# A change to a kernel

A Trainium2 kernel in Tile for eight cores. Each change is traced through the code before it is run; then its result is given, and at the end why.

## The inputs

From the reference program:

~~~python
kernel_name = 'mk_adj_resnorm_d1_adj_r2_a13a8f'
_drawn_inputs = setup_float32
def setup_float32(seed: int=0):
    np.random.seed(seed)
    _w = jnp.asarray
    def _rec_inputs():
        import jax
        import jax.numpy as jnp
        _gk = jax.random.key(0)
        x = -0.0001538 + 1 * jax.random.normal(jax.random.fold_in(_gk, 1), (128, 128, 384), jnp.float32)
        _a = jax.random.bernoulli(jax.random.fold_in(_gk, 2), 0.0625, (128, 128, 128))
        _a = jnp.logical_or(_a, jnp.swapaxes(_a, -1, -2))
        _a = jnp.logical_or(_a, jnp.eye(128, dtype=bool))
        _af = _a.astype(jnp.float32)
        _af = _af * jax.random.uniform(jax.random.fold_in(_gk, 3), (128, 128, 128), jnp.float32, 0.05, 4.42607)
        adj = _af
        return (x, adj)
    x, adj = _rec_inputs()
    def _L0_gnn_setup():
        import jax, jax.numpy as jnp
        import numpy as np
        NUM_HEADS = 12
        HIDDEN = 384
        HEAD = HIDDEN // NUM_HEADS
        SCALE = HIDDEN ** (-0.5)
        key = jax.random.key(0)
        ks = jax.random.split(key, 8)
        B, N = (16, 256)
        std = HIDDEN ** (-0.5)
        return {'x': jax.random.normal(ks[0], (B, N, HIDDEN), dtype=jnp.float32), 'encoding_bias': jax.random.normal(ks[1], (B, N, N), dtype=jnp.float32), 'Wq': jax.random.normal(ks[2], (HIDDEN, HIDDEN), dtype=jnp.float32) * std, 'Wk': jax.random.normal(ks[3], (HIDDEN, HIDDEN), dtype=jnp.float32) * std, 'Wv': jax.random.normal(ks[4], (HIDDEN, HIDDEN), dtype=jnp.float32) * std, 'bv': jax.random.normal(ks[5], (HIDDEN,), dtype=jnp.float32) * 0.01, 'Wo': jax.random.normal(ks[6], (HIDDEN, HIDDEN), dtype=jnp.float32) * std, 'bo': jax.random.normal(ks[7], (HIDDEN,), dtype=jnp.float32) * 0.01}
    _L0_gnn_all = _L0_gnn_setup()
    _L0_gnn_in = {k: v for k, v in _L0_gnn_all.items() if k in ('Wq', 'Wk', 'Wv', 'bv', 'Wo', 'bo')}
    del _L0_gnn_all
    return {'x': x, 'adj': adj, 'L0_gnn_Wq': _L0_gnn_in['Wq'], 'L0_gnn_Wk': _L0_gnn_in['Wk'], 'L0_gnn_Wv': _L0_gnn_in['Wv'], 'L0_gnn_bv': _L0_gnn_in['bv'], 'L0_gnn_Wo': _L0_gnn_in['Wo'], 'L0_gnn_bo': _L0_gnn_in['bo']}
def setup_float32(seed=0):
    import zlib
    import numpy as np
    out = dict(_drawn_inputs(seed))
    spreads = {}
    factors = {'L0_gnn_bv': 5.273, 'L0_gnn_bo': 5.82}
    for name, (base, spread) in spreads.items():
        noise = np.random.default_rng([zlib.crc32(name.encode()), seed]).standard_normal(out[name].shape)
        drawn = base * np.exp(spread * noise) if base else spread * noise
        out[name] = jnp.asarray(drawn.astype(out[name].dtype))
    for name, factor in factors.items():
        out[name] = (out[name] * factor).astype(out[name].dtype)
    return out
def setup_inputs():
    return {k: jnp.asarray(v).astype(jnp.bfloat16) for k, v in setup_float32(0).items()}
~~~

## The kernel

This version passes the check below.

~~~python
from contextlib import ExitStack
from concourse import bass, mybir
from concourse.libnrt import (
    PhysicalAddress,
    get_dma_mask_from_physical,
    logical_to_physical_core_id,
)
from concourse.masks import make_identity
BF = mybir.dt.bfloat16
F32 = mybir.dt.float32
ACT = mybir.ActivationFunctionType
ALU = mybir.AluOpType
ENG = mybir.EngineType
NB = 16
GROUPS = (1, 2, 4, 4, 4, 1)
BUFS = 3
GMAX = max(GROUPS)
NG = len(GROUPS)
START = [sum(GROUPS[:g]) for g in range(NG)]
WHERE = [(g, i) for g in range(NG) for i in range(GROUPS[g])]
H = 12
D = 32
C = 384
N = 128
SCALE = C ** (-0.5)
EPS = 1e-5
CHUNKS = [(1, 0, 128)] * 15 + [(1, 0, 64), (0, 64, 128)]
ARMS = 256
WARM = 22
def input_shard_spec():
    return {}
def _send_plan(arm):
    node = arm.node_id_4 if hasattr(arm, "node_id_4") else arm.pa.node_id
    first = arm.logical - arm.logical % 8
    rank = arm.logical % 8
    src = arm.pa.phys
    dst = logical_to_physical_core_id(first, node & 1, trn_type="TRN2")
    return rank, PhysicalAddress.from_phys(dst), get_dma_mask_from_physical(src % 128, dst)
PRIO = dict(
    xt=-2.69, xe=-3.05, ea=-5.49, qk=-1.75, qe=5.17, pv=0.77,
    ve=5.01, S=-3.12, exp=5.46, P=0.87, PV=-3.88, on=-1.27,
    pt=1.5, ot=1.91, po=-1.9, y=-7.51, sq=12.92, rs=-10.21,
    ln=1.92, xc=-0.72,
)
SPREAD = 1.55
def _prio(key):
    c = key[0]
    if c not in PRIO:
        return {"q": -12.0, "k": -11.0, "v": -3.0, "o": -1.5}.get(key[1] if len(key) > 1 else "", -1.0)
    if c in ("xt", "xe", "ea", "qk", "qe", "pv", "ve"):
        g = key[1]
        if g == 0:
            return -10 + 0.1 * PRIO[c]
        n = GROUPS[g]
        if c in ("xt", "xe", "ea"):
            i = 0.4 * key[2] / n
        elif c in ("qk", "qe"):
            i = 0.4 + 0.4 * ((3 if key[2] == "k" else 0) + key[3]) / 6
        else:
            i = 0.8 + 0.25 * key[2]
        return START[g] + SPREAD * (i - 1) * n + PRIO[c]
    return key[1] + PRIO[c]
class Sched:
    LAT = 0.2
    COLD = 5.6
    LOOK = 0.0
    SLOTS = {"m": 4, "s": 1}
    def __init__(self):
        self.ops, self.end, self.eng_of = {}, {}, {}
    def load(self, key, when):
        self.end[key] = when
        self.eng_of[key] = "-"
    def op(self, key, engs, fn, deps, alloc=(), frees=()):
        self.ops[key] = (engs, fn, deps, _prio(key), list(alloc), list(frees), len(self.ops))
    def run(self):
        readers = {}
        for key, o in self.ops.items():
            for f in o[5]:
                readers.setdefault(f, []).append(key)
        free = {"P": 0.0, "A": 0.0, "D": 0.0, "G": 0.0}
        hist = {"m": [], "s": []}
        left = dict(self.ops)
        out = []
        while left:
            cands = {}
            for key, (engs, fn, deps, prio, alloc, frees, idx) in left.items():
                if any(d not in self.end for d in deps):
                    continue
                slot, ok = 0.0, True
                need = {}
                for pool in alloc:
                    need[pool] = need.get(pool, 0) + 1
                for pool, n in need.items():
                    h = hist[pool]
                    for j in range(n):
                        pos = len(h) + j - self.SLOTS[pool]
                        if pos >= 0:
                            for r in readers[h[pos]]:
                                if r not in self.end:
                                    ok = False
                                else:
                                    slot = max(slot, self.end[r] + self.LAT)
                if not ok:
                    continue
                best = None
                for e, cst in engs.items():
                    t = max(free[e], slot)
                    for d in deps:
                        t = max(t, self.end[d] + (0.0 if self.eng_of[d] == e else self.LAT))
                    if best is None or t + cst < best[0] + best[2]:
                        best = (t, e, cst)
                cands[key] = (best, prio, idx)
            byeng = {}
            for key, (best, prio, idx) in cands.items():
                byeng.setdefault(best[1], []).append((best[0], prio, idx, key, best[2]))
            pick = None
            for e, lst in byeng.items():
                t0 = min(c[0] for c in lst)
                sel = min((c for c in lst if c[0] <= t0 + self.LOOK), key=lambda c: (c[1], c[2]))
                if pick is None or sel[0] < pick[1][0]:
                    pick = (e, sel)
            if pick is None:
                raise RuntimeError("no schedule")
            e, (t, prio, idx, key, cst) = pick
            o = left.pop(key)
            if e == "P" and t < self.COLD:
                cst *= 1.6
            free[e] = t + cst
            self.end[key] = t + cst
            self.eng_of[key] = e
            n = len(o[4])
            for j, pool in enumerate(o[4]):
                hist[pool].append(key if n == 1 else key + (j,))
            out.append((t, len(out), key, e, o[1]))
        out.sort(key=lambda r: (r[0], r[1]))
        self.makespan = max(self.end.values())
        return [(key, e, fn) for _, _, key, e, fn in out]
def kernel(tc, ins, outs):
    nc = tc.nc
    x, adj, out = ins["x"], ins["adj"], outs[0]
    pid = nc.sync.partition_id()
    with ExitStack() as st:
        cst = st.enter_context(tc.sbuf_pool(name="cst", bufs=1))
        ldx = st.enter_context(tc.sbuf_pool(name="ldx", bufs=1))
        grp = st.enter_context(tc.sbuf_pool(name="grp", bufs=BUFS))
        wk = st.enter_context(tc.sbuf_pool(name="wk", bufs=2))
        ps_s = st.enter_context(tc.psum_pool(name="ps_s", bufs=1))
        ps_m = st.enter_context(tc.psum_pool(name="ps_m", bufs=4))
        w_nat = {}
        for nm in ("q", "k", "v", "o"):
            w_nat[nm] = cst.tile([128, 3, C], BF, name="wn_" + nm)
        xs = [ldx.tile([128, GROUPS[g], C], BF, name=f"x{g}") for g in range(NG)]
        ads = [ldx.tile([128, GROUPS[g], N], BF, name=f"a{g}") for g in range(NG)]
        def load_w(eng, nm, key):
            eng.dma_start(out=w_nat[nm][:], in_=ins[key][:, :].rearrange("(a p) c -> p a c", p=128))
        def load_g(g):
            nc.sync.dma_start(
                out=xs[g][:], in_=x[bass.ds(pid * NB + START[g], GROUPS[g]), :, :].rearrange("b n c -> n b c")
            )
            nc.sync.dma_start(
                out=ads[g][:], in_=adj[bass.ds(pid * NB + START[g], GROUPS[g]), :, :].rearrange("b n c -> n b c")
            )
        load_w(nc.scalar, "q", "L0_gnn_Wq")
        load_g(0)
        load_w(nc.scalar, "k", "L0_gnn_Wk")
        load_w(nc.sync, "v", "L0_gnn_Wv")
        load_w(nc.sync, "o", "L0_gnn_Wo")
        bv = cst.tile([128, 3], BF, name="bv")
        bo = cst.tile([1, C], BF, name="bo")
        nc.sync.dma_start(out=bv[:], in_=ins["L0_gnn_bv"].rearrange("(a p) -> p a", p=128))
        nc.sync.dma_start(out=bo[:], in_=ins["L0_gnn_bo"].rearrange("(o c) -> o c", o=1))
        for g in range(1, NG):
            load_g(g)
        ident = cst.tile([128, 128], BF, name="ident")
        make_identity(nc, ident[:])
        ones1 = cst.tile([1, 128], BF, name="ones1")
        nc.vector.memset(ones1[:], 1.0)
        mhalf = cst.tile([128, 1], F32, name="mhalf")
        nc.vector.memset(mhalf[:], -0.5)
        every = cst.tile([128, 8, NB, C], BF, name="every")
        c0 = cst.tile([128, C], F32, name="c0")
        warm = cst.tile([128, 128], BF, name="warm")
        nc.vector.memset(warm[:], 0.0)
        wT = {nm: cst.tile([128, 3, C], BF, name="wT_" + nm) for nm in "qkvo"}
        vaug = [cst.tile([128, GMAX, H, D + 1], BF, name=f"vaug{i}") for i in range(BUFS)]
        for t in vaug:
            nc.vector.memset(t[:, :, :, D], 1.0)
        rall = cst.tile([128, NB, H], F32, name="rall")
        xT, qT, kT, ea, hold = {}, {}, {}, {}, {}
        def copy(eng, dst, src):
            if eng == "A":
                nc.scalar.copy(dst, src)
            else:
                nc.vector.tensor_copy(dst, src)
        def ps(key, shape, dt):
            hold[key] = ps_m.tile(shape, dt, name="m_" + str(key[0]), tag="m")
            return hold[key]
        def cost_a(n):
            return 0.051 + n * 0.000833
        def cost_d(n):
            return 0.066 + n * 0.00104
        sch = Sched()
        def add_w(nm, when):
            sch.load(("w", nm), when)
            for kc in range(3):
                def tr(eng, kc=kc):
                    p = ps(("wt", nm, kc), [128, C], BF)
                    for oc in range(3):
                        nc.tensor.transpose(
                            p[:, oc * 128 : (oc + 1) * 128], w_nat[nm][:, oc, kc * 128 : (kc + 1) * 128], ident[:]
                        )
                def ev(eng, kc=kc):
                    copy(eng, wT[nm][:, kc, :], hold[("wt", nm, kc)][:])
                sch.op(("wt", nm, kc), {"P": 0.2}, tr, [("w", nm)], alloc=["m"])
                sch.op(("we", nm, kc), {"A": 0.37, "D": 0.27}, ev, [("wt", nm, kc)], frees=[("wt", nm, kc)])
        def all_w(nm):
            return [("we", nm, kc) for kc in range(3)]
        def add_c0(when):
            sch.load(("w", "b"), when)
            def mm(eng):
                pc = ps(("c0",), [128, C], F32)
                for c in range(3):
                    nc.tensor.matmul(
                        pc[:],
                        lhsT=bv[:, c : c + 1].to_broadcast([128, 128]),
                        rhs=wT["o"][:, c, :],
                        start=c == 0,
                        stop=False,
                    )
                nc.tensor.matmul(pc[:], lhsT=ones1[:], rhs=bo[:], start=False, stop=True)
            def ev(eng):
                copy(eng, c0[:], hold[("c0",)][:])
            sch.op(("c0",), {"P": 0.8}, mm, all_w("o") + [("w", "b")], alloc=["m"])
            sch.op(("c0e",), {"A": 0.37, "D": 0.47}, ev, [("c0",)], frees=[("c0",)])
        def add_group(g, when):
            n = GROUPS[g]
            sch.load(("x", g), when)
            sch.load(("ad", g), when + 0.2)
            done_g = [("S", b) for b in range(START[g - BUFS], START[g - BUFS + 1])] if g >= BUFS else []
            done_v = [("PV", b) for b in range(START[g - BUFS], START[g - BUFS + 1])] if g >= BUFS else []
            done_x = (
                [("pv", g - BUFS, i) for i in range(GROUPS[g - BUFS])]
                + [("qk", g - BUFS, nm, oc) for nm in "qk" for oc in range(3)]
                if g >= BUFS
                else []
            )
            done_e = [("P", b) for b in range(START[g - BUFS], START[g - BUFS + 1])] if g >= BUFS else []
            xe = []
            for b0 in range(0, n, 2):
                nb = min(2, n - b0)
                def tr(eng, b0=b0, nb=nb):
                    if g not in xT:
                        xT[g] = grp.tile([128, 3, GMAX * N], BF, name="xT")
                        ea[g] = grp.tile([128, GMAX, N], BF, name="ea")
                    p = ps(("xt", g, b0), [128, 2, 4, 128], BF)
                    for i in range(nb):
                        for kc in range(3):
                            nc.tensor.transpose(
                                p[:, i, kc, :], xs[g][:, b0 + i, kc * 128 : (kc + 1) * 128], ident[:]
                            )
                        nc.tensor.transpose(p[:, i, 3, :], ads[g][:, b0 + i, :], ident[:])
                sch.op(("xt", g, b0), {"P": 0.265 * nb}, tr, [("x", g), ("ad", g)] + done_x + done_e, alloc=["m"])
                for i in range(nb):
                    def ev(eng, b0=b0, i=i):
                        b = b0 + i
                        copy(eng, xT[g][:, :, b * N : (b + 1) * N], hold[("xt", g, b0)][:, i, 0:3, :])
                    sch.op(("xe", g, b0 + i), {"A": 0.37, "D": 0.27}, ev, [("xt", g, b0)], frees=[("xt", g, b0)])
                    xe.append(("xe", g, b0 + i))
                def eaf(eng, b0=b0, nb=nb):
                    nc.scalar.activation(ea[g][:, b0 : b0 + nb, :], hold[("xt", g, b0)][:, 0:nb, 3, :], ACT.Exp)
                sch.op(("ea", g, b0), {"A": 0.16 + 0.05 * nb}, eaf, [("xt", g, b0)], frees=[("xt", g, b0)])
            for nm in "qk":
                tab = qT if nm == "q" else kT
                for oc in range(3):
                    def mm(eng, nm=nm, oc=oc, tab=tab):
                        if g not in tab:
                            tab[g] = grp.tile([128, 3, GMAX * N], BF, name=nm + "T")
                        p = ps(("qk", g, nm, oc), [128, GMAX * N], F32)
                        for kc in range(3):
                            nc.tensor.matmul(
                                p[:, 0 : n * N],
                                lhsT=wT[nm][:, kc, oc * 128 : (oc + 1) * 128],
                                rhs=xT[g][:, kc, 0 : n * N],
                                start=kc == 0,
                                stop=kc == 2,
                            )
                    def ev(eng, nm=nm, oc=oc, tab=tab):
                        copy(eng, tab[g][:, oc, 0 : n * N], hold[("qk", g, nm, oc)][:, 0 : n * N])
                    key = ("qk", g, nm, oc)
                    sch.op(key, {"P": 0.198 * n}, mm, xe + all_w(nm) + done_g, alloc=["m"])
                    sch.op(
                        ("qe", g, nm, oc),
                        {"A": cost_a(n * N), "D": cost_d(n * N)},
                        ev,
                        [key],
                        frees=[key],
                    )
            for i in range(n):
                def mm(eng, i=i):
                    p = ps(("pv", g, i), [128, C], F32)
                    for kc in range(3):
                        nc.tensor.matmul(
                            p[:],
                            lhsT=xT[g][:, kc, i * N : (i + 1) * N],
                            rhs=wT["v"][:, kc, :],
                            start=kc == 0,
                            stop=kc == 2,
                        )
                def ev(eng, i=i):
                    copy(eng, vaug[g % BUFS][:, i, :, 0:D], hold[("pv", g, i)][:].rearrange("p (h d) -> p h d", d=D))
                key = ("pv", g, i)
                sch.op(key, {"P": 0.59}, mm, [("xe", g, i)] + all_w("v") + done_v, alloc=["m"])
                sch.op(("ve", g, i), {"A": 0.371, "D": 0.465}, ev, [key], frees=[key])
        sl, el, P, xc, onl, otl, yl, sml, rsl = {}, {}, {}, {}, {}, {}, {}, {}, {}
        def add_batch(b):
            g, i = WHERE[b]
            def f_s(eng):
                s = ps_s.tile([128, 4, 512], F32, name="s")
                for c in range(3):
                    for r in range(4):
                        nc.tensor.matmul(
                            s[:, r, c * 128 : (c + 1) * 128],
                            lhsT=kT[g][32 * r : 32 * r + 32, c, i * N : (i + 1) * N],
                            rhs=qT[g][32 * r : 32 * r + 32, c, i * N : (i + 1) * N],
                            start=True,
                            stop=True,
                            tile_position=(32 * r, 0),
                        )
                sl[b] = s
            def f_exp(eng):
                el[b] = wk.tile([128, 4, 3, N], BF, name="e")
                nc.scalar.activation(
                    el[b][:], sl[b][:, :, 0:384].rearrange("p r (c n) -> p r c n", c=3), ACT.Exp, scale=SCALE
                )
            def f_p(eng):
                P[b] = wk.tile([128, 4, 3, N], BF, name="p")
                nc.vector.tensor_tensor(
                    P[b][:].rearrange("p r c n -> p (r c) n"),
                    el[b][:].rearrange("p r c n -> p (r c) n"),
                    ea[g][:, i : i + 1, :].to_broadcast([128, 12, N]),
                    ALU.mult,
                )
            def f_pv(eng):
                o = ps(("o", b), [128, H, D + 1], F32)
                for h in range(H):
                    c, r = divmod(h, 4)
                    nc.tensor.matmul(
                        o[:, h, :], lhsT=P[b][:, r, c, :], rhs=vaug[g % BUFS][:, i, h, :], start=True, stop=True
                    )
            def f_on(eng):
                o = hold[("o", b)]
                nc.vector.reciprocal(rall[:, b, :], o[:, :, D])
                on = wk.tile([128, H, D], BF, name="on")
                nc.vector.tensor_tensor(
                    on[:], o[:, :, 0:D], rall[:, b, :].unsqueeze(2).to_broadcast([128, H, D]), ALU.mult
                )
                onl[b] = on
            def f_pt(eng):
                pt = ps(("pt", b), [128, C], BF)
                onf = onl[b][:].rearrange("p h d -> p (h d)")
                for c in range(3):
                    nc.tensor.transpose(pt[:, c * 128 : (c + 1) * 128], onf[:, c * 128 : (c + 1) * 128], ident[:])
            def f_ot(eng):
                otl[b] = wk.tile([128, 3, N], BF, name="oT")
                copy(eng, otl[b][:], hold[("pt", b)][:].rearrange("p (c n) -> p c n", c=3))
            def f_po(eng):
                po = ps(("po", b), [128, C], F32)
                for c in range(3):
                    nc.tensor.matmul(po[:], lhsT=otl[b][:, c, :], rhs=wT["o"][:, c, :], start=c == 0, stop=c == 2)
            def f_xc(eng):
                xc[b] = wk.tile([128, C], F32, name="xc", bufs=3)
                nc.gpsimd.tensor_tensor(xc[b][:], xs[g][:, i, :], c0[:], ALU.add)
            def f_y(eng):
                y = wk.tile([128, C], F32, name="y", bufs=3)
                sm = wk.tile([128, 4], F32, name="sm", bufs=3)
                nc.vector.scalar_tensor_tensor(
                    y[:], hold[("po", b)][:], 1.0, xc[b][:], ALU.mult, ALU.add, accum_out=sm[:, 0:1]
                )
                nc.vector.tensor_scalar(sm[:, 1:2], sm[:, 0:1], -1.0 / C, None, ALU.mult)
                yl[b], sml[b] = y, sm
            def f_sq(eng):
                junk = wk.tile([128, C], BF, name="junk")
                y, sm = yl[b], sml[b]
                if eng == "A":
                    nc.scalar.activation(junk[:], y[:], ACT.Square, bias=sm[:, 1:2], accum_out=sm[:, 2:3])
                else:
                    nc.vector.scalar_tensor_tensor(
                        junk[:], y[:], sm[:, 1:2], y[:], ALU.add, ALU.mult, accum_out=sm[:, 2:3]
                    )
            def f_rs(eng):
                sm = sml[b]
                nc.gpsimd.tensor_scalar(sm[:, 3:4], sm[:, 2:3], 1.0 / C, EPS, ALU.mult, ALU.add)
                rsl[b] = wk.tile([128, 1], F32, name="rs", bufs=3)
                nc.gpsimd.tensor_tensor(rsl[b][:], sm[:, 3:4], mhalf[:], ALU.pow)
            def f_ln(eng):
                e = nc.gpsimd if eng == "G" else nc.vector
                e.tensor_scalar(every[:, 0, b, :], yl[b][:], sml[b][:, 1:2], rsl[b][:], ALU.add, ALU.mult)
            def old(name, n=2):
                return [(name, b - n)] if b >= n else []
            nmd = [("qe", g, nm, oc) for nm in "qk" for oc in range(3)]
            sch.op(("S", b), {"P": 0.4}, f_s, nmd, alloc=["s"])
            sch.op(("exp", b), {"A": 1.33}, f_exp, [("S", b)] + old("P"), frees=[("S", b)])
            sch.op(("P", b), {"D": 0.87}, f_p, [("exp", b), ("ea", g, i - i % 2)] + old("PV"))
            sch.op(("PV", b), {"P": 0.5}, f_pv, [("P", b), ("ve", g, i)], alloc=["m"])
            sch.op(("on", b), {"D": 0.75}, f_on, [("PV", b)] + old("pt"), frees=[("PV", b)])
            sch.op(("pt", b), {"P": 0.2}, f_pt, [("on", b)], alloc=["m"])
            sch.op(("ot", b), {"A": 0.37, "D": 0.27}, f_ot, [("pt", b)] + old("po"), frees=[("pt", b)])
            sch.op(("po", b), {"P": 0.59}, f_po, [("ot", b)] + all_w("o"), alloc=["m"])
            sch.op(("xc", b), {"G": 0.9}, f_xc, [("c0e",)] + old("y", 3))
            sch.op(("y", b), {"D": 0.67}, f_y, [("po", b), ("xc", b)] + old("ln", 3), frees=[("po", b)])
            sch.op(("sq", b), {"A": 0.6, "D": 0.6}, f_sq, [("y", b)])
            sch.op(("rs", b), {"G": 0.8}, f_rs, [("sq", b)])
            sch.op(("ln", b), {"G": 0.7, "D": 0.5}, f_ln, [("rs", b)])
        cc = st.enter_context(
            tc.collective(replica_groups=[list(range(8))], shared_outs=[every[:, 1:8, :, :]], sems=len(CHUNKS))
        )
        outv = out[:, :, :].rearrange("(r b) n c -> n r b c", r=8)
        tiny = cst.tile([128, 1], F32, name="tiny")
        nc.vector.memset(tiny[:], 0.0)
        def masks0(arm):
            node = arm.pa.node_id & 1
            first = arm.logical - arm.logical % 8
            dst = arm.pa.phys % 128
            res = []
            for r in range(1, 8):
                src = logical_to_physical_core_id(first + r, node, trn_type="TRN2")
                res.append(bin(get_dma_mask_from_physical(src, dst)).count("1"))
            return res
        def exchange(k):
            nb, p0, p1 = CHUNKS[k]
            b1 = sum(c[0] for c in CHUNKS[: k + 1])
            b0 = b1 - max(nb, 1)
            sem = cc.sems[k]
            for arm in tc.SwitchCoreId([ENG.Pool, ENG.SP], n=ARMS):
                rank, pa, mask = _send_plan(arm)
                if rank == 0:
                    if k == 0:
                        cc.wait_entry_barrier(synchronizes=[tiny[:]])
                    cc.wait_inc(sem, sum(masks0(arm)), acquire=[every[p0:p1, 1:8, b0:b1, :]])
                    for b in range(b0, b1):
                        nc.sync.dma_start(out=outv[p0:p1, :, b, :], in_=every[p0:p1, :, b, :])
                else:
                    cc.remote_dma(
                        every[p0:p1, rank, b0:b1, :],
                        every[p0:p1, 0, b0:b1, :],
                        remote_sem=sem,
                        pid=pa.pnc,
                        routing_id=pa.rid,
                        dma_engine_mask=mask,
                    )
        st.enter_context(tc.manual_schedule(engines={ENG.PE, ENG.Activation, ENG.DVE}))
        pw = ps_m.tile([128, 512], F32, name="pwarm", tag="m")
        for _ in range(WARM):
            nc.tensor.matmul(pw[:, 0:128], lhsT=warm[:], rhs=warm[:], start=True, stop=True)
        add_group(0, 4.1)
        add_w("q", 2.95)
        add_w("k", 3.85)
        add_w("v", 5.2)
        add_w("o", 6.1)
        add_c0(6.3)
        for g in range(1, NG):
            add_group(g, 6.1 + sum(GROUPS[1 : g + 1]) * 0.46)
        for b in range(NB):
            add_batch(b)
        k, ready = 0, set()
        for key, eng, fn in sch.run():
            fn(eng)
            if key[0] == "ln":
                ready.add(key[1])
            while k < len(CHUNKS) and all(b in ready for b in range(sum(c[0] for c in CHUNKS[: k + 1]))):
                exchange(k)
                k += 1
~~~

## The check

Each version is built for the chip and then run in the instruction-level simulator with its race detector on. The run must end, and the outputs must be finite and agree with the reference within bounds. A version can fail by a data race, a semaphore race, a deadlock, NaN or inf, wrong values, a read of memory that it has not written, or a refusal by the build. The simulator fills memory that was never written with NaN and refuses most reads of bytes that still belong to an earlier tile. Tile gives a tile its slot at its first write; tiles of one tag take their slots in the order in which the code first writes them, while other ready work may be reordered; a deadlock over slots is found when the kernel is built.

## Change 1, to the kernel above

~~~diff
--- before.py
+++ after.py
@@ -26,6 +26,7 @@
 EPS = 1e-5
 CHUNKS = [(1, 0, 128)] * 15 + [(1, 0, 64), (0, 64, 128)]
 ARMS = 256
+RLO, RHI, ALIM = 1e-30, 1e15, 30.0
 WARM = 22
 def input_shard_spec():
     return {}
@@ -45,6 +46,10 @@
 SPREAD = 1.55
 def _prio(key):
     c = key[0]
+    if c == "adc":
+        return -10.0
+    if c == "chk":
+        return 99.0
     if c not in PRIO:
         return {"q": -12.0, "k": -11.0, "v": -3.0, "o": -1.5}.get(key[1] if len(key) > 1 else "", -1.0)
     if c in ("xt", "xe", "ea", "qk", "qe", "pv", "ve"):
@@ -139,8 +144,9 @@
     nc = tc.nc
     x, adj, out = ins["x"], ins["adj"], outs[0]
     pid = nc.sync.partition_id()
-    with ExitStack() as st:
-        cst = st.enter_context(tc.sbuf_pool(name="cst", bufs=1))
+    with ExitStack() as outer:
+        cst = outer.enter_context(tc.sbuf_pool(name="cst", bufs=1))
+        st = outer.enter_context(ExitStack())
         ldx = st.enter_context(tc.sbuf_pool(name="ldx", bufs=1))
         grp = st.enter_context(tc.sbuf_pool(name="grp", bufs=BUFS))
         wk = st.enter_context(tc.sbuf_pool(name="wk", bufs=2))
@@ -186,6 +192,11 @@
         for t in vaug:
             nc.vector.memset(t[:, :, :, D], 1.0)
         rall = cst.tile([128, NB, H], F32, name="rall")
+        amax = cst.tile([128, NG], F32, name="amax")
+        bad = cst.tile([128, 8, 32], BF, name="bad")
+        nc.vector.memset(bad[:], 0.0)
+        onesc = cst.tile([128, 1], BF, name="onesc")
+        nc.vector.memset(onesc[:], 1.0)
         xT, qT, kT, ea, hold = {}, {}, {}, {}, {}
         def copy(eng, dst, src):
             if eng == "A":
@@ -245,6 +256,15 @@
                 else []
             )
             done_e = [("P", b) for b in range(START[g - BUFS], START[g - BUFS + 1])] if g >= BUFS else []
+            def adc(eng):
+                nc.vector.tensor_reduce(
+                    amax[:, g : g + 1],
+                    ads[g][:].rearrange("p b n -> p (b n)"),
+                    mybir.AxisListType.X,
+                    ALU.max,
+                    apply_absolute_value=True,
+                )
+            sch.op(("adc", g), {"D": 0.08 + 0.135 * n}, adc, [("ad", g)])
             xe = []
             for b0 in range(0, n, 2):
                 nb = min(2, n - b0)
@@ -411,8 +431,26 @@
             sch.op(("sq", b), {"A": 0.6, "D": 0.6}, f_sq, [("y", b)])
             sch.op(("rs", b), {"G": 0.8}, f_rs, [("sq", b)])
             sch.op(("ln", b), {"G": 0.7, "D": 0.5}, f_ln, [("rs", b)])
+        def add_check():
+            def f(eng):
+                rr = rall[:].rearrange("p b h -> p (b h)")
+                u = wk.tile([128, NB * H], F32, name="cu")
+                cnt = wk.tile([128, 4], F32, name="cnt")
+                nc.vector.tensor_scalar(u[:], rr, RLO, RHI, ALU.max, ALU.min)
+                nc.vector.scalar_tensor_tensor(u[:], u[:], 1.0, rr, ALU.mult, ALU.is_equal)
+                nc.vector.scalar_tensor_tensor(
+                    u[:], rr, 1.0 / N, u[:], ALU.not_equal, ALU.mult, accum_out=cnt[:, 0:1]
+                )
+                nc.vector.tensor_reduce(cnt[:, 1:2], amax[:], mybir.AxisListType.X, ALU.max)
+                nc.vector.tensor_scalar(cnt[:, 2:3], cnt[:, 0:1], float(NB * H), None, ALU.is_lt)
+                nc.vector.scalar_tensor_tensor(bad[:, 0, 0:1], cnt[:, 1:2], ALIM, cnt[:, 2:3], ALU.is_gt, ALU.max)
+            sch.op(("chk",), {"D": 1.5}, f, [("on", b) for b in range(NB)] + [("adc", g) for g in range(NG)])
         cc = st.enter_context(
-            tc.collective(replica_groups=[list(range(8))], shared_outs=[every[:, 1:8, :, :]], sems=len(CHUNKS))
+            tc.collective(
+                replica_groups=[list(range(8))],
+                shared_outs=[every[:, 1:8, :, :], bad[:, 1:8, :]],
+                sems=len(CHUNKS) + 1,
+            )
         )
         outv = out[:, :, :].rearrange("(r b) n c -> n r b c", r=8)
         tiny = cst.tile([128, 1], F32, name="tiny")
@@ -448,6 +486,21 @@
                         routing_id=pa.rid,
                         dma_engine_mask=mask,
                     )
+        def exchange_bad():
+            sem = cc.sems[len(CHUNKS)]
+            for arm in tc.SwitchCoreId([ENG.Pool], n=ARMS):
+                rank, pa, mask = _send_plan(arm)
+                if rank == 0:
+                    cc.wait_inc(sem, sum(masks0(arm)), acquire=[bad[:, 1:8, :]])
+                else:
+                    cc.remote_dma(
+                        bad[:, rank, 0:2],
+                        bad[:, 0, 0:2],
+                        remote_sem=sem,
+                        pid=pa.pnc,
+                        routing_id=pa.rid,
+                        dma_engine_mask=mask,
+                    )
         st.enter_context(tc.manual_schedule(engines={ENG.PE, ENG.Activation, ENG.DVE}))
         pw = ps_m.tile([128, 512], F32, name="pwarm", tag="m")
         for _ in range(WARM):
@@ -462,6 +515,7 @@
             add_group(g, 6.1 + sum(GROUPS[1 : g + 1]) * 0.46)
         for b in range(NB):
             add_batch(b)
+        add_check()
         k, ready = 0, set()
         for key, eng, fn in sch.run():
             fn(eng)
@@ -470,3 +524,124 @@
             while k < len(CHUNKS) and all(b in ready for b in range(sum(c[0] for c in CHUNKS[: k + 1]))):
                 exchange(k)
                 k += 1
+        exchange_bad()
+        pb = ps_m.tile([1, 8], F32, name="pbad", tag="m")
+        nc.tensor.matmul(pb[:], lhsT=onesc[:], rhs=bad[:, :, 0], start=True, stop=True)
+        flag = cst.tile([1, 1], mybir.dt.int32, name="flag")
+        with nc.allow_low_precision("counts of rows, exact"):
+            nc.vector.tensor_reduce(flag[:], pb[:], mybir.AxisListType.X, ALU.add)
+        st.close()
+        count = nc.values_load(flag[0:1, 0:1], min_val=0, max_val=1024)
+        with tc.If(count > 0):
+            _exact(tc, ins, out, wT, ident, ones1, mhalf, bo)
+def _exact(tc, ins, out, wT, ident, ones1, mhalf, bo):
+    nc = tc.nc
+    x, adj = ins["x"], ins["adj"]
+    AX = mybir.AxisListType.X
+    with ExitStack() as st:
+        cp = st.enter_context(tc.sbuf_pool(name="xcst", bufs=1))
+        sb = st.enter_context(tc.sbuf_pool(name="xsb", bufs=1))
+        ps_s = st.enter_context(tc.psum_pool(name="xps_s", bufs=1))
+        ps_m = st.enter_context(tc.psum_pool(name="xps_m", bufs=4))
+        bvr = cp.tile([1, C], BF, name="bvr")
+        nc.sync.dma_start(out=bvr[:], in_=ins["L0_gnn_bv"].rearrange("(o c) -> o c", o=1))
+        rows = {}
+        for nm, row in (("v", bvr), ("o", bo)):
+            p = ps_m.tile([128, C], F32, name="xpb", tag="m")
+            nc.tensor.matmul(p[:], lhsT=ones1[:], rhs=row[:], start=True, stop=True)
+            rows[nm] = cp.tile([128, C], F32, name="xrow_" + nm)
+            nc.vector.tensor_copy(rows[nm][:], p[:])
+        with tc.For_i(0, 128, 1) as ib:
+            xb = sb.tile([128, C], BF, name="xb")
+            ab = sb.tile([128, N], BF, name="ab")
+            nc.sync.dma_start(out=xb[:], in_=x[bass.ds(ib, 1), :, :].rearrange("o n c -> n (o c)"))
+            nc.sync.dma_start(out=ab[:], in_=adj[bass.ds(ib, 1), :, :].rearrange("o n c -> n (o c)"))
+            def transposed(src, name):
+                p = ps_m.tile([128, C], BF, name="xpt", tag="m")
+                for c in range(3):
+                    nc.tensor.transpose(p[:, c * 128 : (c + 1) * 128], src[:, c * 128 : (c + 1) * 128], ident[:])
+                t = sb.tile([128, 3, N], BF, name=name)
+                nc.vector.tensor_copy(t[:], p[:].rearrange("p (c n) -> p c n", c=3))
+                return t
+            def project(lhs, nm):
+                p = ps_m.tile([128, C], F32, name="xpp", tag="m")
+                for kc in range(3):
+                    nc.tensor.matmul(p[:], lhsT=lhs[:, kc, :], rhs=wT[nm][:, kc, :], start=kc == 0, stop=kc == 2)
+                return p
+            xt = transposed(xb, "xt")
+            qk = {}
+            for nm in "qk":
+                p = ps_m.tile([128, 3, N], F32, name="xpq", tag="m")
+                for oc in range(3):
+                    for kc in range(3):
+                        nc.tensor.matmul(
+                            p[:, oc, :],
+                            lhsT=wT[nm][:, kc, oc * 128 : (oc + 1) * 128],
+                            rhs=xt[:, kc, :],
+                            start=kc == 0,
+                            stop=kc == 2,
+                        )
+                qk[nm] = sb.tile([128, 3, N], BF, name="x" + nm)
+                nc.scalar.copy(qk[nm][:], p[:])
+            v = sb.tile([128, C], BF, name="xv")
+            nc.vector.tensor_tensor(v[:], project(xt, "v")[:], rows["v"][:], ALU.add)
+            s = ps_s.tile([128, 4, 512], F32, name="xs")
+            for c in range(3):
+                for r in range(4):
+                    nc.tensor.matmul(
+                        s[:, r, c * 128 : (c + 1) * 128],
+                        lhsT=qk["q"][32 * r : 32 * r + 32, c, :],
+                        rhs=qk["k"][32 * r : 32 * r + 32, c, :],
+                        start=True,
+                        stop=True,
+                        tile_position=(32 * r, 0),
+                    )
+            a = sb.tile([128, 12, N], F32, name="xa")
+            for r in range(4):
+                nc.vector.scalar_tensor_tensor(
+                    a[:, 3 * r : 3 * r + 3, :],
+                    s[:, r, 0:384].rearrange("p (c n) -> p c n", c=3),
+                    SCALE,
+                    ab[:].unsqueeze(1).to_broadcast([128, 3, N]),
+                    ALU.mult,
+                    ALU.add,
+                )
+            st4 = sb.tile([128, 4, H], F32, name="xst")
+            mx, mn, z, t = (st4[:, j, :] for j in range(4))
+            nc.vector.tensor_reduce(mx, a[:], AX, ALU.max)
+            nc.vector.tensor_reduce(mn, a[:], AX, ALU.min)
+            nc.vector.tensor_tensor(a[:], a[:], mx.unsqueeze(2).to_broadcast([128, 12, N]), ALU.subtract)
+            nc.scalar.activation(a[:], a[:], ACT.Exp)
+            nc.vector.tensor_reduce(z, a[:], AX, ALU.add)
+            nc.vector.reciprocal(z, z)
+            nc.vector.tensor_scalar(t, mx, 0.0, None, ALU.is_equal)
+            nc.vector.scalar_tensor_tensor(t, mn, 0.0, t, ALU.is_equal, ALU.mult)
+            nc.vector.tensor_scalar(t, t, -1.0, 1.0, ALU.mult, ALU.add)
+            nc.vector.tensor_tensor(z, z, t, ALU.mult)
+            pn = sb.tile([128, 12, N], BF, name="xpn")
+            nc.vector.tensor_tensor(pn[:], a[:], z.unsqueeze(2).to_broadcast([128, 12, N]), ALU.mult)
+            pT = sb.tile([128, 12, N], BF, name="xpT")
+            for q in range(3):
+                p = ps_m.tile([128, 4, N], BF, name="xpx", tag="m")
+                for j in range(4):
+                    nc.tensor.transpose(p[:, j, :], pn[:, 4 * q + j, :], ident[:])
+                nc.vector.tensor_copy(pT[:, 4 * q : 4 * q + 4, :], p[:])
+            o = ps_m.tile([128, H, D], F32, name="xo", tag="m")
+            for h in range(H):
+                c, r = divmod(h, 4)
+                nc.tensor.matmul(
+                    o[:, h, :], lhsT=pT[:, 3 * r + c, :], rhs=v[:, h * D : (h + 1) * D], start=True, stop=True
+                )
+            on = sb.tile([128, C], BF, name="xon")
+            nc.vector.tensor_copy(on[:], o[:].rearrange("p h d -> p (h d)"))
+            y = sb.tile([128, C], F32, name="xy")
+            nc.vector.tensor_tensor(y[:], project(transposed(on, "xot"), "o")[:], rows["o"][:], ALU.add)
+            sm = sb.tile([128, 4], F32, name="xsm")
+            nc.vector.scalar_tensor_tensor(y[:], y[:], 1.0, xb[:], ALU.mult, ALU.add, accum_out=sm[:, 0:1])
+            nc.vector.tensor_scalar(sm[:, 1:2], sm[:, 0:1], -1.0 / C, None, ALU.mult)
+            ob = sb.tile([128, C], BF, name="xob")
+            nc.scalar.activation(ob[:], y[:], ACT.Square, bias=sm[:, 1:2], accum_out=sm[:, 2:3])
+            nc.vector.tensor_scalar(sm[:, 2:3], sm[:, 2:3], 1.0 / C, EPS, ALU.mult, ALU.add)
+            nc.gpsimd.tensor_tensor(sm[:, 3:4], sm[:, 2:3], mhalf[:], ALU.pow)
+            nc.vector.tensor_scalar(ob[:], y[:], sm[:, 1:2], sm[:, 3:4], ALU.add, ALU.mult)
+            nc.sync.dma_start(out=out[bass.ds(ib, 1), :, :].rearrange("o n c -> n (o c)"), in_=ob[:])
~~~

### Trace

1. The hunks in order.
 - Constants `RLO, RHI, ALIM`; `_prio` gives `adc` -10 and `chk` 99.
 - Pool nesting: `cst` moves to `outer`; the other pools, `cc` and `manual_schedule` stay in `st`.
 - New `cst` tiles: `amax` [128,6] F32, `bad` [128,8,32] BF (memset 0), `onesc` [128,1] BF.
 - `adc` op per group: DVE reads `ads[g]` and writes `amax[:, g]`.
 - `add_check`: DVE with `wk` tags `cu` and `cnt`, writing `bad[:, 0, 0:1]`.
 - Collective: `bad[:, 1:8, :]` joins `shared_outs`; 18 semaphores instead of 17.
 - `exchange_bad`: Pool switch on `cc.sems[17]`.
 - Tail: `pb` in tag `m`, `flag` int32 in `cst`, `st.close()`, `values_load`, `tc.If`, `_exact`.

2. SBUF, bytes per partition.
 - `cst`: `every` 98304, `w_nat` and `wT` 18432, `vaug` 9504, `c0` 1536, `bo` 768, `rall` 768, `ident`, `ones1` and `warm` 768, new `bad` 512, small tiles about 300: about 130900.
 - `ldx`: 12288 + 4096 = 16384. `grp`: 3 × 10240 = 30720.
 - `wk`: `e` and `p` 12288, `on`, `oT` and `junk` 4608, `xc` and `y` 9216, `sm` and `rs` about 200, new `cu` 2 × 768 and `cnt` about 64: about 27900.
 - The total is about 205900 against about 208 KiB, leaving about 7 KB.
 - `_exact` adds about 25 KB only after `st.close()` has given back about 75 KB.

3. PSUM. `ps_s` holds [128,4,512] F32, four banks; `ps_m` has four slots of one bank, eight in all. `pb` [1,8] takes an `m` slot after the last `po`, whose reader `y` is already emitted. `xps_s` and `xps_m` again need 4 + 4, after `st.close()` has closed the first pair.

4. Does the list scheduler still finish? `("adc", g)` depends on `("ad", g)`, which `sch.load(("ad", g), when + 0.2)` supplies. `("chk",)` depends on the sixteen `on` and six `adc` keys, all added before `sch.run()`. Neither allocates from `m` or `s`, so `readers[h[pos]]` is never asked for them.

5. The shifted DVE times reorder emission. Could a `wk` slot wait for a reader emitted later? `exp` b waits for `P` b-2 (`e`, 2 slots), `y` b for `ln` b-3 (`y` and `sm`, 3 slots), and `rs` b follows `y` b. For b = 0, 8 and 15 the releasing reader is scheduled first. `cu` and `cnt` are allocated once in two slots. Waits point only to instructions emitted earlier, so no cycle arises.

6. `adc`, g = 0: `ads[0]` [128,1,128] viewed as [128,128]; g = 3: [128,512]; g = 5: [128,128]. Output is one F32 column each. Input and output lie in SBUF on DVE and reduce along the free axis, which the engine does. All six columns are written before `tensor_reduce(cnt[:, 1:2], amax[:], ...)`.

7. `f` of `add_check`. `rr` is [128,192], written by `nc.vector.reciprocal(rall[:, b, :], ...)` for all b. `u` becomes the clamp, then 1 where the clamp equals `rr`, then 1 where `rr` also differs from 1/128; `cnt[:, 0:1]` takes the accumulator, `cnt[:, 1:2]` the maximum, `cnt[:, 2:3]` the test below 192. Column 3 is neither written nor read. These are same-engine dependent DVE instructions; the Trainium skill's VectorE page warns that the DRAIN does not make such a read safe, but every operand is a tracked tile and receives its semaphores.

8. What is the flag on these inputs? Adjacency lies in 0 to 4.43, below 30. The row sum holds about 113 terms near 1 and some 15 near 19, so about 400 varied by scores of spread near 0.3. The reciprocal is near 0.0025, inside [1e-30, 1e15], and exactly 1/128 is very unlikely. `cnt[:, 0]` = 192, `is_lt` gives 0, and `bad[:, 0, 0]` = 0. A stray hit would only start `_exact`.

9. Who writes `bad` before its reads? The memset covers [128,8,32] on every core; `chk` overwrites column 0 of row 0. The send reads `bad[:, 0, 0:2]`, column 1 being memset zero, and lands in `bad[:, rank, 0:2]` on rank 0. The matmul reads `bad[:, :, 0]`, [128,8]. On ranks 1 to 7 slots 1:8 are still memset zeros, finite.

10. Could the early memset on rank 0 race with a remote write? The memset precedes `tc.collective(... shared_outs=[every[:, 1:8, :, :], bad[:, 1:8, :]] ...)` in the code, and `bad` is named there, so the ready signal its peers wait for is the thing that must follow the memset. The `synchronizes=[tiny[:]]` argument does not list `bad`. The inside of the collective is not printed. In time the send comes after all sixteen batches, microseconds after the memset. No printed line shows a break, but this is the least documented edge.

11. Semaphore 17 has seven senders and one use. Each sender adds what its `mask` popcount gives, and rank 0 waits for `sum(masks0(arm))`, summed over the same seven source and destination pairs. No other transfer uses `cc.sems[len(CHUNKS)]`, so no foreign increment can meet the wait. The skill's DMA page says only the full count means all data landed, and the wait is for the full count. Senders wait on nothing from rank 0 after its ready signal, so there is no cross-core cycle.

12. Does the PE matmul on rank 0 follow the wait? `acquire=[bad[:, 1:8, :]]` in the Pool arm counts as an access to the bytes the matmul reads, and the matmul comes later in the code. On the other ranks the arm only reads. PE and DVE are under `manual_schedule`, with issue after `chk` on DVE.

13. Operand legality in the tail. lhsT is [128,1] BF and rhs [128,8] BF with a 64-byte step, both SBUF; the output is [1,8] F32, start and stop True, within one bank. DVE reduces PSUM F32 into int32 SBUF inside `allow_low_precision`. `count` is at most 1024 = 128 × 8, matching `max_val`. `flag` is in `cst`, so it outlives `st.close()`.

14. Lifetimes. `_exact` takes `wT`, `ident`, `ones1`, `mhalf` and `bo`, all from `cst`. `st.close()` unwinds `manual_schedule`, `cc`, PSUM, `wk`, `grp`, `ldx`; nothing from these is named afterwards, `pb` having been read earlier.

15. `_exact` must still build.
 - Scores: row tile r writes bank r of `xs`, so different row tiles never share a bank.
 - `xpq`: three groups in one bank, each finished before the next start clears bits.
 - DVE operands: `project(...)` PSUM with `rows` SBUF, `s` PSUM with `ab` SBUF: one PSUM input each.
 - Pool touches only `sm` and `mhalf`, SBUF. PSUM transposes are BF in and BF out, unit step and even runs.
 - Head order: h = 4c + r sits at 3r + c in `a`, and `pT[:, 3 * r + c, :]` reads it there.
 - `xsb` tiles have distinct names, each first written once per trip. Loop trips 0, 64 and 127 address DRAM rows 0, 64 and 127 of 128.

16. Results on the ordinary path come from the unchanged batch code and chunk exchanges; the only writer after them is inside `tc.If(count > 0)`, skipped when the count is 0.

17. Weighing. No certain fault was found. The riskiest new access is the remote write into `bad[:, rank, 0:2]` after rank 0's memset, closed by the memset preceding `tc.collective` with `bad[:, 1:8, :]` in `shared_outs`. Next comes a possible build refusal in the rarely run `_exact`, where no operand proved illegal. The forecast is a pass.

Verdict before the run: it passes the check (chance of passing: 82 in 100).

### Result

The version passed the check.

## Why change 1 passed

A near version failed with a data race:

~~~text
concourse.bass_interp.WorkerRaceCondition: Worker process crashed during simulation: 1 (exit code 1)
Worker 1 raised bass_rust.RaceCondition: Multi-core race on bad_175: prior op issued by core 0, current op issued by core 1 (detected on core 0)
WRITE(bad_175) without proper synchronization with prior op WRITE(bad_175) which is core 0 DVE instruction #146, but this WRITE is only synchronized with core 0 DVE instructions through #7.
The two writes touch different bytes of one aligned 4-byte SBUF block, which the hardware read-modify-writes as a unit.
[cut]
~~~

From that version to this one:

~~~diff
--- before.py
+++ after.py
@@ -194,5 +194,5 @@
         rall = cst.tile([128, NB, H], F32, name="rall")
         amax = cst.tile([128, NG], F32, name="amax")
-        bad = cst.tile([128, 8], BF, name="bad")
+        bad = cst.tile([128, 8, 32], BF, name="bad")
         nc.vector.memset(bad[:], 0.0)
         onesc = cst.tile([128, 1], BF, name="onesc")
@@ -444,10 +444,10 @@
                 nc.vector.tensor_reduce(cnt[:, 1:2], amax[:], mybir.AxisListType.X, ALU.max)
                 nc.vector.tensor_scalar(cnt[:, 2:3], cnt[:, 0:1], float(NB * H), None, ALU.is_lt)
-                nc.vector.scalar_tensor_tensor(bad[:, 0:1], cnt[:, 1:2], ALIM, cnt[:, 2:3], ALU.is_gt, ALU.max)
+                nc.vector.scalar_tensor_tensor(bad[:, 0, 0:1], cnt[:, 1:2], ALIM, cnt[:, 2:3], ALU.is_gt, ALU.max)
             sch.op(("chk",), {"D": 1.5}, f, [("on", b) for b in range(NB)] + [("adc", g) for g in range(NG)])
         cc = st.enter_context(
             tc.collective(
                 replica_groups=[list(range(8))],
-                shared_outs=[every[:, 1:8, :, :], bad[:, 1:8]],
+                shared_outs=[every[:, 1:8, :, :], bad[:, 1:8, :]],
                 sems=len(CHUNKS) + 1,
             )
@@ -492,9 +492,9 @@
                 rank, pa, mask = _send_plan(arm)
                 if rank == 0:
-                    cc.wait_inc(sem, sum(masks0(arm)), acquire=[bad[:, 1:8]])
+                    cc.wait_inc(sem, sum(masks0(arm)), acquire=[bad[:, 1:8, :]])
                 else:
                     cc.remote_dma(
-                        bad[:, rank : rank + 1],
-                        bad[:, 0:1],
+                        bad[:, rank, 0:2],
+                        bad[:, 0, 0:2],
                         remote_sem=sem,
                         pid=pa.pnc,
@@ -527,5 +527,5 @@
         exchange_bad()
         pb = ps_m.tile([1, 8], F32, name="pbad", tag="m")
-        nc.tensor.matmul(pb[:], lhsT=onesc[:], rhs=bad[:], start=True, stop=True)
+        nc.tensor.matmul(pb[:], lhsT=onesc[:], rhs=bad[:, :, 0], start=True, stop=True)
         flag = cst.tile([1, 1], mybir.dt.int32, name="flag")
         with nc.allow_low_precision("counts of rows, exact"):
~~~

The place most easily broken is `bad`, where rank 0's DVE writes its own flag while seven peers push theirs into the same tile, and nothing orders the pushes with that write. The ready signal orders them only after early DVE work: the near run names core 0 DVE instruction #146 as the prior write, and core 1's write as synchronized only through #7. DVE writes `bad` only in the early memset and in the last instruction of `add_check`, so instruction #146 is the latter.

In the near version `bad` is `[128, 8]` in BF. Slot 0 is bytes 0 to 1 of each partition and slot 1 is bytes 2 to 3, so core 1's `bad[:, rank : rank + 1]` falls in the aligned 4-byte block that DVE writes through `bad[:, 0:1]`. The message states the rule for these two writes, DVE's and a peer's push: different bytes of one aligned 4-byte SBUF block still conflict, because the block is read, modified and written as a unit.

Here `bad = cst.tile([128, 8, 32], BF, name="bad")` puts slots 32 × 2 = 64 bytes apart. DVE touches the block at byte 0, and core 1 writes bytes 64 to 67. `bad[:, rank, 0:2]` makes each push one whole 4-byte block per partition. The missing order remains, but no bytes or block need it.

On a chip. No chip run of this version is shown, and a pass in the simulator leaves that open.

The trace in hindsight. The forecast was right, but by a partial cause. Step 10 tested the early memset against the push; the risky pair was the later `chk` write and the push. Steps 9 and 13 had the facts, `bad[:, rank, 0:2]` and "a 64-byte step", but never asked about 4-byte blocks.

False: step 5, "For b = 0, 8 and 15 the releasing reader is scheduled first": b = 0 has none, since `old` returns an empty list there. Step 12, "counts as an access to the bytes", holds for the ordering: the declaration executes nothing; the later matmul itself waits for the count.

Step 10 rested on the unprinted collective, and step 11's increment per sender on its unprinted code. The pass settles both for the simulator. Running `_exact` with a nonzero count: not run.

To carry over. When peers push small flags into one tile that the local engine also writes, compute the byte range of each slot and check that no push shares an aligned 4-byte SBUF block with an unordered write of the local engine, even when their elements differ.
